# Startup reordering: split first x load, later parameter arithmetic, regrouped first attention tiles, shorter warm-up

A Trainium2 kernel in raw Bass, reviewed for correctness before it was run.

## The reference

~~~python
import numpy as np
import jax
import jax.numpy as jnp
def _softmax(x, axis=-1):
    return jax.nn.softmax(x, axis=axis)
def _gelu(x):
    return jax.nn.gelu(x, approximate=True)
def _silu(x):
    return jax.nn.silu(x)
def _sigmoid(x):
    return jax.nn.sigmoid(x)
def _layernorm(x, axis=-1, eps=1e-05):
    m = jnp.mean(x, axis=axis, keepdims=True)
    v = jnp.var(x, axis=axis, keepdims=True)
    return (x - m) / jnp.sqrt(v + eps)
def _scatter_add(tgt, idx, src, axis=0):
    return tgt.at[idx].add(src)
def _segment_sum(src, seg, n):
    return jax.ops.segment_sum(src, seg, n)
kernel_name = 'mk_flamingo_gated_d1_seqx_r4_43e1e3'
def setup_inputs(seed: int=0):
    np.random.seed(seed)
    _w = jnp.asarray
    def _rec_inputs():
        import jax
        import jax.numpy as jnp
        _rk = jax.random.key(seed)
        x = -0.000125 + 0.9999 * jax.random.normal(jax.random.fold_in(_rk, 1), (2, 512, 1024), jnp.float32)
        _lenS = 512 - jax.random.randint(jax.random.fold_in(_rk, 7), (2,), 0, max(1, 512 // 4) + 1, jnp.int32)
        _lenS2 = 1024 - jax.random.randint(jax.random.fold_in(_rk, 8), (2,), 0, max(1, 1024 // 4) + 1, jnp.int32)
        _ctx_4096P = jax.random.normal(jax.random.fold_in(_rk, 11), (2, 16, 1024), jnp.float32)
        _ctx_4096c = jax.random.dirichlet(jax.random.fold_in(_rk, 511), 0.3 * jnp.ones((16,), jnp.float32), (2, 1024))
        _ctx_4096t = jnp.einsum('bsk,bkd->bsd', _ctx_4096c, _ctx_4096P)
        _ctx_4096t = _ctx_4096t * jax.lax.rsqrt(jnp.mean(jnp.square(_ctx_4096t)) + 1e-12) * 0.953939
        ctx_4096 = -5.72187e-05 + 0.999849 * (_ctx_4096t + 0.3 * jax.random.normal(jax.random.fold_in(_rk, 611), (2, 1024, 1024), jnp.float32))
        _g = jax.random.normal(jax.random.fold_in(_rk, 9001), (2, 1), jnp.float32)
        _g = jnp.sign(_g) * jnp.maximum(jnp.abs(_g), 1.0) + (_g == 0) * 1.0
        g_xattn = _g[0]
        g_ffn = _g[1]
        return (x, ctx_4096, g_xattn, g_ffn)
    x, ctx_4096, g_xattn, g_ffn = _rec_inputs()
    def _L0_xattn_setup():
        import jax, jax.numpy as jnp
        import numpy as np
        QMIN = 0.0
        QMAX = 255.0
        def fake_quant(x, scale, zp):
            s = scale.reshape(())
            z = zp.reshape(())
            q = jnp.clip(jnp.round(x / s + z), QMIN, QMAX)
            return (q - z) * s
        key = jax.random.key(seed)
        k1, k2 = jax.random.split(key)
        B, M, K, N = (4, 512, 1024, 1024)
        x1 = jax.random.normal(k1, (B, M, K), dtype=jnp.float32)
        x2 = jax.random.normal(k2, (B, K, N), dtype=jnp.float32)
        x1_scale = jnp.full((1,), 8.0 / 255.0, dtype=jnp.float32)
        x1_zp = jnp.full((1,), 128.0, dtype=jnp.float32)
        x2_scale = jnp.full((1,), 8.0 / 255.0, dtype=jnp.float32)
        x2_zp = jnp.full((1,), 128.0, dtype=jnp.float32)
        return {'x1': x1, 'x2': x2, 'x1_scale': x1_scale, 'x1_zp': x1_zp, 'x2_scale': x2_scale, 'x2_zp': x2_zp}
    _L0_xattn_all = _L0_xattn_setup()
    _L0_xattn_in = {k: v for k, v in _L0_xattn_all.items() if k in ('x1_scale', 'x1_zp', 'x2_scale', 'x2_zp')}
    del _L0_xattn_all
    def _L0_ffn_setup():
        import jax, jax.numpy as jnp
        import numpy as np
        def _simulate_fp8_e4m3(w):
            return w.astype(jnp.float8_e4m3fn).astype(jnp.float32)
        key = jax.random.key(seed)
        k_x, k_w, k_s, k_b = jax.random.split(key, 4)
        B, S, D_in, D_out = (4, 512, 1024, 1024)
        x = jax.random.normal(k_x, (B, S, D_in), dtype=jnp.bfloat16)
        w_real = jax.random.normal(k_w, (D_out, D_in), dtype=jnp.float32) * 0.02
        weight_scale = jnp.array([0.001], dtype=jnp.float32)
        weight = _simulate_fp8_e4m3(w_real / weight_scale)
        bias = jax.random.normal(k_b, (D_out,), dtype=jnp.float32) * 0.02
        return {'x': x, 'weight': weight, 'weight_scale': weight_scale, 'bias': bias}
    _L0_ffn_all = _L0_ffn_setup()
    _L0_ffn_in = {k: v for k, v in _L0_ffn_all.items() if k in ('weight', 'weight_scale', 'bias')}
    del _L0_ffn_all
    return {'x': x, 'ctx_4096': ctx_4096, 'g_xattn': g_xattn, 'g_ffn': g_ffn, 'L0_xattn_x1_scale': _L0_xattn_in['x1_scale'], 'L0_xattn_x1_zp': _L0_xattn_in['x1_zp'], 'L0_xattn_x2_scale': _L0_xattn_in['x2_scale'], 'L0_xattn_x2_zp': _L0_xattn_in['x2_zp'], 'L0_ffn_weight': _L0_ffn_in['weight'], 'L0_ffn_weight_scale': _L0_ffn_in['weight_scale'], 'L0_ffn_bias': _L0_ffn_in['bias']}
def reference(x, ctx_4096, g_xattn, g_ffn, L0_xattn_x1_scale, L0_xattn_x1_zp, L0_xattn_x2_scale, L0_xattn_x2_zp, L0_ffn_weight, L0_ffn_weight_scale, L0_ffn_bias):
    import jax
    import jax.numpy as jnp
    def _L0_xattn_ref(x1, x2, x1_scale, x1_zp, x2_scale, x2_zp):
        import jax, jax.numpy as jnp
        import numpy as np
        QMIN = 0.0
        QMAX = 255.0
        def fake_quant(x, scale, zp):
            s = scale.reshape(())
            z = zp.reshape(())
            q = jnp.clip(jnp.round(x / s + z), QMIN, QMAX)
            return (q - z) * s
        q1 = fake_quant(x1, x1_scale, x1_zp)
        q2 = fake_quant(x2, x2_scale, x2_zp)
        return jnp.matmul(q1, q2)
    def _L0_ffn_ref(x, weight, weight_scale, bias):
        import jax, jax.numpy as jnp
        import numpy as np
        def _simulate_fp8_e4m3(w):
            return w.astype(jnp.float8_e4m3fn).astype(jnp.float32)
        out_dtype = x.dtype
        w_deq = (weight * weight_scale).astype(out_dtype)
        out = jnp.einsum('bsi,oi->bso', x, w_deq)
        out = out + bias.astype(out_dtype)
        return out.astype(out_dtype)
    x = x + jnp.tanh(g_xattn[0]) * _L0_xattn_ref(_layernorm(x, axis=-1), ctx_4096, L0_xattn_x1_scale, L0_xattn_x1_zp, L0_xattn_x2_scale, L0_xattn_x2_zp)
    x = x + jnp.tanh(g_ffn[0]) * _L0_ffn_ref(_layernorm(x, axis=-1), L0_ffn_weight, L0_ffn_weight_scale, L0_ffn_bias)
    return x
_drawn_inputs = setup_inputs
def setup_inputs(seed=0):
    import zlib
    import numpy as np
    out = dict(_drawn_inputs(seed))
    spreads = {}
    factors = {'L0_ffn_bias': 64.0}
    for name, (base, spread) in spreads.items():
        noise = np.random.default_rng([zlib.crc32(name.encode()), seed]).standard_normal(out[name].shape)
        drawn = base * np.exp(spread * noise) if base else spread * noise
        out[name] = jnp.asarray(drawn.astype(out[name].dtype))
    for name, factor in factors.items():
        out[name] = (out[name] * factor).astype(out[name].dtype)
    return out
~~~

## The kernel before

This version passed the check below.

~~~python
import concourse.bass as bass
from concourse import mybir
from contextlib import ExitStack
def gated_quant_matmul_ffn_kernel(nc, x, ctx_kv, w_t, bias, params, out):
    fp32, bf16, fp16, u8 = mybir.dt.float32, mybir.dt.bfloat16, mybir.dt.float16, mybir.dt.uint8
    ALU = mybir.AluOpType
    ACT = mybir.ActivationFunctionType
    P = 128
    BATCH, SEQ, D = x.shape
    KT = D // P
    TPB = SEQ // P
    NT = BATCH * TPB
    HB = 512
    NH = D // HB
    KH = KT // NH
    EPS = 1e-5
    RING = 4
    SPLIT = 4
    DVE_CTX = 4
    LOOP = range(2, NT - 2)
    WARM = (90, 12)
    LIFT = 2.0 ** 10
    x_rows = x.rearrange("b (t p) d -> (b t) p d", p=P)
    out_rows = out.rearrange("b (t p) d -> (b t) p d", p=P)
    ctx_rows = ctx_kv.rearrange("b (k p) n -> b k p n", p=P)
    w_rows = w_t.rearrange("(k p) n -> k p n", p=P)
    def half(h):
        return slice(h * HB, (h + 1) * HB)
    def u8_count(b, k):
        return KT * b + k + 1 - (1 if (b, k) >= (0, DVE_CTX) else 0)
    def slot(t):
        return bass.ds(t, 1)
    def k_half(rows, h):
        return rows[:, h * KH:(h + 1) * KH, :].rearrange("p k m -> p (k m)")
    stack = ExitStack()
    with stack:
        def sb(name, shape, dt):
            return stack.enter_context(nc.sbuf_tensor(name, shape, dt))
        def pb(name, shape, dt):
            return stack.enter_context(nc.psum_tensor(name, shape, dt))
        def sem(name):
            return stack.enter_context(nc.semaphore(name))
        y = sb("y", [P, NT, D], fp32)
        x_u8 = sb("x_u8", [P, 2, D], u8)
        x_q = sb("x_q", [P, 2, D], bf16)
        norm = sb("norm", [P, D], fp32)
        ctx_raw = sb("ctx_raw", [P, KT, D], fp32)
        ctx_u8 = sb("ctx_u8", [P, RING, D], u8)
        ctx_q = sb("ctx_q", [P, KT, D], bf16)
        w_raw = sb("w_raw", [P, KT, D], fp32)
        w16 = sb("w16", [P, KT, D], fp16)
        aT = sb("aT", [P, NT, KT, P], bf16)
        n_hi = sb("n_hi", [P, NT, KT, P], fp16)
        n_lo = sb("n_lo", [P, NT, KT, P], fp16)
        bias_g = sb("bias_g", [P, D], fp32)
        ident = sb("ident", [P, P], fp32)
        ident_bf = sb("ident_bf", [P, P], bf16)
        par = sb("par", [P, 7], fp32)
        g1, g2, scale1, scale2, zero1, zero2, ws = (par[:, i:i + 1] for i in range(7))
        tanh_g = sb("tanh_g", [P, 2], fp32)
        inv2 = sb("inv2", [P, 1], fp32)
        nzero2 = sb("nzero2", [P, 1], fp32)
        scale1_sq = sb("scale1_sq", [P, 1], fp32)
        scale_product = sb("scale_product", [P, 1], fp32)
        att_unit = sb("att_unit", [P, 1], fp32)
        ffn_unit = sb("ffn_unit", [P, 1], fp32)
        neg_half = sb("neg_half", [P, 1], fp32)
        x_stats = sb("x_stats", [P, NT, NH, 6], fp32)
        x_mv = sb("x_mv", [P, NT, 2], fp32)
        x_var = sb("x_var", [P, NT], fp32)
        x_alpha = sb("x_alpha", [P, NT], fp32)
        x_gamma = sb("x_gamma", [P, NT], fp32)
        y_stats = sb("y_stats", [P, 2, NH, 6], fp32)
        y_mv = sb("y_mv", [P, 2, 2], fp32)
        y_var = sb("y_var", [P, 2], fp32)
        y_alpha = sb("y_alpha", [P, 2], fp32)
        ones_col = sb("ones_col", [P, 1], fp32)
        zeros_u8 = sb("zeros_u8", [P, 2], u8)
        w_differs = sb("w_differs", [P, 4, D], u8)
        inexact = sb("inexact", [P, KT + 2], fp32)
        inexact_sum = sb("inexact_sum", [1, 1], mybir.dt.int32)
        rowsT = sb("rowsT", [P, D], fp32)
        att_bank, ffn_bank, yT_bank = pb("att_bank", [P, D], fp32), pb("ffn_bank", [P, D], fp32), pb("yT_bank", [P, D], fp32)
        xT_bank = pb("xT_bank", [P, 2, D], bf16)
        first_banks = (att_bank, yT_bank, ffn_bank)
        params_in, bias_in = sem("params_in"), sem("bias_in")
        x_in = [sem(f"x_in{i}") for i in range(NT)]
        ctx_in = [sem(f"ctx_in{i}") for i in range(KT)]
        w_in = [sem(f"w_in{i}") for i in range(KT)]
        out_written = sem("out_written")
        pool_const, ident_ready = sem("pool_const"), sem("ident_ready")
        tanh_ready, par_chain, par_ready = sem("tanh_ready"), sem("par_chain"), sem("par_ready")
        bias_ready = sem("bias_ready")
        x_stats_ready, x_mv_ready, x_var_ready = sem("x_stats_ready"), sem("x_mv_ready"), sem("x_var_ready")
        x_alpha_ready, x_gamma_ready = sem("x_alpha_ready"), sem("x_gamma_ready")
        x_u8_ready, x_q_ready, xT_ready, aT_ready = sem("x_u8_ready"), sem("x_q_ready"), sem("xT_ready"), sem("aT_ready")
        ctx_u8_dve = sem("ctx_u8_dve")
        ctx_u8_ready, ctx_q_pool, ctx_q_dve = sem("ctx_u8_ready"), sem("ctx_q_pool"), sem("ctx_q_dve")
        w16_pool, w16_act = sem("w16_pool"), sem("w16_act")
        att_done, y_ready, y_stats_ready, y_mv_ready = sem("att_done"), sem("y_ready"), sem("y_stats_ready"), sem("y_mv_ready")
        y_var_ready = sem("y_var_ready")
        y_alpha_ready, norm_ready, yT_ready = sem("y_alpha_ready"), sem("norm_ready"), sem("yT_ready")
        hi_ready, lo_ready, y_bias_ready = sem("hi_ready"), sem("lo_ready"), sem("y_bias_ready")
        ffn_done, out_ready = sem("ffn_done"), sem("out_ready")
        zeros_checked, w_checked = sem("zeros_checked"), sem("w_checked")
        inexact_counted, inexact_ready = sem("inexact_counted"), sem("inexact_ready")
        gen_x_in, gen_ctx_in, gen_out_written = sem("gen_x_in"), sem("gen_ctx_in"), sem("gen_out_written")
        gen_ctx_u8_ready, gen_ctx_ready, gen_x_u8_ready = sem("gen_ctx_u8_ready"), sem("gen_ctx_ready"), sem("gen_x_u8_ready")
        gen_norm_ready, gen_normT_ready, gen_rowsT_ready = sem("gen_norm_ready"), sem("gen_normT_ready"), sem("gen_rowsT_ready")
        gen_att_done, gen_y_ready, gen_stats_ready = sem("gen_att_done"), sem("gen_y_ready"), sem("gen_stats_ready")
        gen_mv_ready, gen_var_ready, gen_alpha_ready = sem("gen_mv_ready"), sem("gen_var_ready"), sem("gen_alpha_ready")
        gen_bias_ready, gen_ffn_done, gen_out_ready = sem("gen_bias_ready"), sem("gen_ffn_done"), sem("gen_out_ready")
        dve_gate = sem("dve_gate")
        def any_inexact(engine):
            engine.wait_ge(inexact_ready, 1)
            return engine.value_load(inexact_sum[0:1, 0:1]) > 0
        block = stack.enter_context(nc.Block())
        @block.sync
        def _(sp):
            def load_x(t):
                sp.dma_start(y[:, t, :], x_rows[t]).then_inc(x_in[t], 16)
            def load_ctx(b, k):
                if b == 1:
                    if k == DVE_CTX:
                        sp.wait_ge(ctx_u8_dve, 1)
                    else:
                        sp.wait_ge(ctx_u8_ready, u8_count(0, k))
                sp.dma_start(ctx_raw[:, k, :], ctx_rows[b, k]).then_inc(ctx_in[k], 16)
            sp.dma_start(par[:, :], params).then_inc(params_in, 16)
            load_x(0)
            load_x(1)
            load_ctx(0, 0)
            load_ctx(0, 1)
            load_x(2)
            for k in range(2, KT - 2):
                load_ctx(0, k)
            load_x(3)
            for k in range(KT - 2, KT):
                load_ctx(0, k)
            for k in range(KT):
                sp.dma_start(w_raw[:, k, :], w_rows[k]).then_inc(w_in[k], 16)
            sp.dma_start(bias_g[:, :], bias.partition_broadcast(P)).then_inc(bias_in, 16)
            for k in range(KH):
                load_ctx(1, k)
            load_x(TPB)
            for k in range(KH, KT):
                load_ctx(1, k)
            for t in range(TPB + 1, NT):
                load_x(t)
            with sp.Fori(0, NT) as t:
                for h in range(NH):
                    sp.wait_ge(out_ready, NH * t + h + 1)
                    sp.dma_start(out_rows[t][:, half(h)], y[:, t, half(h)]).then_inc(out_written, 16)
            general = any_inexact(sp)
            sp.wait_ge(out_written, 16 * NT * NH)
            with sp.If(general):
                sp.dma_start(y[:, :, :], x_rows.rearrange("t p d -> p t d")).then_inc(gen_x_in, 16)
                for b in range(BATCH):
                    if b > 0:
                        sp.wait_ge(gen_att_done, TPB * b)
                    sp.dma_start(ctx_raw[:, :, :], ctx_rows[b].rearrange("k p n -> p k n")).then_inc(gen_ctx_in, 16)
                with sp.Fori(0, NT) as t:
                    sp.wait_ge(gen_out_ready, t + 1)
                    sp.dma_start(out_rows[t], y[:, t, :]).then_inc(gen_out_written, 16)
                sp.wait_ge(gen_out_written, 16 * NT)
        @block.gpsimd
        def _(pool):
            nc.gpsimd.memset(neg_half[:, :], -0.5).then_inc(pool_const, 1)
            nc.gpsimd.memset(ones_col[:, :], 1.0).then_inc(pool_const, 1)
            nc.gpsimd.memset(ident[:, :], 0.0).then_inc(pool_const, 1)
            pool.wait_ge(pool_const, 3)
            nc.gpsimd.affine_select(out=ident[:, :], in_=ident[:, :], compare_op=ALU.not_equal, fill=1.0, base=0,
                                    pattern=[[-1, P]], channel_multiplier=1).then_inc(pool_const, 1)
            pool.wait_ge(pool_const, 4)
            nc.gpsimd.tensor_copy(ident_bf[:, :], ident[:, :]).then_inc(ident_ready, 1)
            def x_root(t):
                pool.wait_ge(x_var_ready, t + 1)
                nc.gpsimd.tensor_tensor(x_alpha[:, t:t + 1], x_var[:, t:t + 1], neg_half[:, :],
                                        ALU.pow).then_inc(x_alpha_ready, 1)
            def y_root(t, s):
                pool.wait_ge(y_var_ready, t + 1)
                nc.gpsimd.tensor_tensor(y_alpha[:, s:s + 1], y_var[:, s:s + 1], neg_half[:, :],
                                        ALU.pow).then_inc(y_alpha_ready, 1)
            def centre_ctx(b, k):
                pool.wait_ge(ctx_u8_ready, u8_count(b, k))
                nc.gpsimd.tensor_scalar(ctx_q[:, k, :], ctx_u8[:, k % RING, :], nzero2[:, :], 1.0, ALU.add,
                                        ALU.mult).then_inc(ctx_q_pool, 1)
            def cast_w(k):
                pool.wait_ge(w_in[k], 16)
                nc.gpsimd.tensor_scalar(w16[:, k, :], w_raw[:, k, :], 1.0, 1.0, ALU.mult,
                                        ALU.mult).then_inc(w16_pool, 1)
            def add_bias(t):
                pool.wait_ge(norm_ready, t + 1)
                nc.gpsimd.tensor_tensor(y[:, t, :], y[:, t, :], bias_g[:, :], ALU.add).then_inc(y_bias_ready, 1)
            pool.wait_ge(par_ready, 1)
            x_root(0)
            x_root(1)
            centre_ctx(0, 0)
            centre_ctx(0, 1)
            x_root(2)
            centre_ctx(0, 2)
            centre_ctx(0, 3)
            x_root(3)
            for k in range(3):
                cast_w(k)
            y_root(0, 0)
            cast_w(3)
            cast_w(4)
            cast_w(5)
            y_root(1, 1)
            pool.wait_ge(bias_in, 16)
            nc.gpsimd.tensor_scalar(bias_g[:, :], bias_g[:, :], tanh_g[:, 1:2], 1.0, ALU.mult,
                                    ALU.mult).then_inc(bias_ready, 1)
            pool.wait_ge(bias_ready, 1)
            add_bias(0)
            pool.wait_ge(att_done, TPB)
            centre_ctx(1, 0)
            y_root(2, 0)
            centre_ctx(1, 1)
            add_bias(1)
            centre_ctx(1, 2)
            centre_ctx(1, 3)
            y_root(3, 1)
            centre_ctx(1, 4)
            x_root(TPB)
            centre_ctx(1, 5)
            centre_ctx(1, 6)
            add_bias(2)
            centre_ctx(1, 7)
            x_root(TPB + 1)
            add_bias(3)
            y_root(TPB, 0)
            x_root(TPB + 2)
            x_root(TPB + 3)
            with pool.Fori(LOOP.start + 1, LOOP.stop) as t:
                add_bias(t + 1)
                y_root(t + 2, 0)
            add_bias(NT - 1)
            with pool.If(any_inexact(pool)):
                with pool.Fori(0, NT) as t:
                    pool.wait_ge(gen_var_ready, t + 1)
                    nc.gpsimd.tensor_tensor(y_alpha[:, 0:1], y_var[:, 0:1], neg_half[:, :],
                                            ALU.pow).then_inc(gen_alpha_ready, 1)
        @block.scalar
        def _(act):
            act.wait_ge(params_in, 16)
            nc.scalar.activation(tanh_g[:, :], par[:, 0:2], ACT.Tanh).then_inc(tanh_ready, 1)
            def quantise_ctx(b, k):
                act.wait_ge(ctx_in[k], 16 * (b + 1))
                if b == 0 and k >= RING:
                    act.wait_ge(ctx_q_pool, k - RING + 1)
                if b == 1 and k < RING:
                    act.wait_ge(ctx_q_dve, k + 1)
                if b == 1 and k >= RING:
                    act.wait_ge(ctx_q_pool, SPLIT + k - RING + 1)
                nc.scalar.activation(ctx_u8[:, k % RING, :], ctx_raw[:, k, :], ACT.Identity, bias=zero2,
                                     scale=inv2[:, :]).then_inc(ctx_u8_ready, 1)
            def cast_w(k):
                act.wait_ge(w_in[k], 16)
                nc.scalar.copy(w16[:, k, :], w_raw[:, k, :]).then_inc(w16_act, 1)
            def keep_xT(t, s):
                act.wait_ge(xT_ready, t + 1)
                nc.scalar.copy(aT[:, t, :, :].rearrange("p k m -> p (k m)"), xT_bank[:, s, :]).then_inc(aT_ready, 1)
            def keep_high(t):
                for h in range(NH):
                    act.wait_ge(yT_ready, NH * t + h + 1)
                    nc.scalar.copy(k_half(n_hi[:, t], h), yT_bank[:, half(h)]).then_inc(hi_ready, 1)
            act.wait_ge(par_ready, 1)
            quantise_ctx(0, 0)
            quantise_ctx(0, 1)
            keep_xT(0, 0)
            quantise_ctx(0, 2)
            keep_xT(1, 1)
            quantise_ctx(0, 3)
            keep_xT(2, 0)
            for k in range(DVE_CTX + 1, KT):
                quantise_ctx(0, k)
            keep_xT(3, 1)
            keep_high(0)
            cast_w(6)
            cast_w(7)
            quantise_ctx(1, 0)
            keep_high(1)
            for k in range(1, KT - 2):
                quantise_ctx(1, k)
            keep_high(2)
            for k in range(KT - 2, KT):
                quantise_ctx(1, k)
            with act.Fori(LOOP.start, LOOP.stop) as t:
                keep_high(t + 1)
                keep_xT(t + 2, 0)
            keep_high(NT - 1)
        @block.vector
        def _(dve):
            dve.wait_ge(params_in, 16)
            nc.vector.reciprocal(inv2[:, :], scale2).then_inc(par_chain, 1)
            nc.vector.tensor_tensor(scale_product[:, :], scale1, scale2, ALU.mult).then_inc(par_chain, 1)
            nc.vector.tensor_tensor(scale1_sq[:, :], scale1, scale1, ALU.mult).then_inc(par_chain, 1)
            nc.vector.tensor_scalar(nzero2[:, :], zero2, -1.0, None, ALU.mult).then_inc(par_chain, 1)
            dve.wait_ge(tanh_ready, 1)
            dve.wait_ge(par_chain, 4)
            nc.vector.tensor_tensor(att_unit[:, :], scale_product[:, :], tanh_g[:, 0:1], ALU.mult).then_inc(par_chain, 1)
            nc.vector.tensor_scalar(ffn_unit[:, :], tanh_g[:, 1:2], ws, 1.0 / LIFT, ALU.mult,
                                    ALU.mult).then_inc(par_ready, 1)
            def x_statistics(t):
                dve.wait_ge(x_in[t], 16)
                for h in range(NH):
                    nc.vector.bn_stats(x_stats[:, t, h, :], y[:, t, half(h)]).then_inc(x_stats_ready, 1)
                dve.wait_ge(x_stats_ready, NH * (t + 1))
                nc.vector.bn_aggr(x_mv[:, t, :], x_stats[:, t, :, :].rearrange("p h s -> p (h s)")).then_inc(x_mv_ready, 1)
                dve.wait_ge(x_mv_ready, t + 1)
                nc.vector.tensor_scalar(x_var[:, t:t + 1], x_mv[:, t, 1:2], EPS, scale1_sq[:, :], ALU.add,
                                        ALU.mult).then_inc(x_var_ready, 1)
            def x_shift(t):
                dve.wait_ge(x_alpha_ready, t + 1)
                nc.vector.tensor_scalar(x_gamma[:, t:t + 1], x_mv[:, t, 0:1], x_alpha[:, t:t + 1], zero1, ALU.mult,
                                        ALU.subtract).then_inc(x_gamma_ready, 1)
            def quantise_x(t, s):
                dve.wait_ge(x_gamma_ready, t + 1)
                nc.vector.tensor_scalar(x_u8[:, s, :], y[:, t, :], x_alpha[:, slot(t)], x_gamma[:, slot(t)], ALU.mult,
                                        ALU.subtract).then_inc(x_u8_ready, 1)
            def centre_x(t, s):
                dve.wait_ge(x_u8_ready, t + 1)
                nc.vector.tensor_scalar(x_q[:, s, :], x_u8[:, s, :], zero1, None, ALU.subtract).then_inc(x_q_ready, 1)
            def quantise_ctx(k):
                dve.wait_ge(ctx_in[k], 16)
                dve.wait_ge(ctx_q_pool, k - RING + 1)
                nc.vector.tensor_scalar(ctx_u8[:, k % RING, :], ctx_raw[:, k, :], inv2[:, :], zero2, ALU.mult,
                                        ALU.add).then_inc(ctx_u8_dve, 1)
            def centre_ctx(k):
                if k == DVE_CTX:
                    dve.wait_ge(ctx_u8_dve, 1)
                else:
                    dve.wait_ge(ctx_u8_ready, u8_count(0, k))
                nc.vector.tensor_scalar(ctx_q[:, k, :], ctx_u8[:, k % RING, :], zero2, None,
                                        ALU.subtract).then_inc(ctx_q_dve, 1)
            def add_attention(t, bank, halves=range(NH)):
                dve.wait_ge(att_done, t + 1)
                for h in halves:
                    nc.vector.scalar_tensor_tensor(out=y[:, t, half(h)], in0=bank[:, half(h)], scalar=att_unit[:, :],
                                                   in1=y[:, t, half(h)], op0=ALU.mult, op1=ALU.add).then_inc(y_ready, 1)
            def y_variance(s):
                return nc.vector.tensor_scalar(y_var[:, s:s + 1], y_mv[:, s, 1:2], EPS, LIFT ** -2, ALU.add, ALU.mult)
            def y_statistics(t, s):
                for h in range(NH):
                    dve.wait_ge(y_ready, NH * t + h + 1)
                    dve.sem_inc(dve_gate)
                    nc.vector.bn_stats(y_stats[:, s, h, :], y[:, t, half(h)]).then_inc(y_stats_ready, 1)
                dve.wait_ge(y_stats_ready, NH * t + NH)
                dve.sem_inc(dve_gate)
                nc.vector.bn_aggr(y_mv[:, s, :], y_stats[:, s, :, :].rearrange("p h s -> p (h s)")).then_inc(y_mv_ready, 1)
                dve.wait_ge(y_mv_ready, t + 1)
                y_variance(s).then_inc(y_var_ready, 1)
            def normalise(t, s, first=False):
                dve.wait_ge(y_alpha_ready, t + 1)
                if not first:
                    dve.wait_ge(yT_ready, NH * t)
                nc.vector.tensor_scalar(norm[:, :], y[:, t, :], y_mv[:, s, 0:1], y_alpha[:, s:s + 1], ALU.subtract,
                                        ALU.mult).then_inc(norm_ready, 1)
            def keep_low(t):
                for h in range(NH):
                    dve.wait_ge(hi_ready, NH * t + h + 1)
                    nc.vector.tensor_tensor(k_half(n_lo[:, t], h), yT_bank[:, half(h)], k_half(n_hi[:, t], h),
                                            ALU.subtract).then_inc(lo_ready, 1)
            def add_ffn(t, h):
                dve.wait_ge(y_bias_ready, t + 1)
                dve.wait_ge(ffn_done, NH * t + h + 1)
                nc.vector.scalar_tensor_tensor(out=y[:, t, half(h)], in0=ffn_bank[:, half(h)], scalar=ffn_unit[:, :],
                                               in1=y[:, t, half(h)], op0=ALU.mult, op1=ALU.add).then_inc(out_ready, 1)
            def check_zeros():
                zeros = par[:, 4:6]
                nc.vector.tensor_scalar(zeros_u8[:, :], zeros, 1.0, None, ALU.mult).then_inc(zeros_checked, 1)
                dve.wait_ge(zeros_checked, 1)
                nc.vector.tensor_tensor(inexact[:, KT:KT + 2], zeros_u8[:, :], zeros, ALU.not_equal).then_inc(zeros_checked, 1)
            def check_w(k, s):
                nc.vector.scalar_tensor_tensor(out=w_differs[:, s, :], in0=w16[:, k, :], scalar=1.0, in1=w_raw[:, k, :],
                                               op0=ALU.mult, op1=ALU.not_equal,
                                               accum_out=inexact[:, slot(k)]).then_inc(w_checked, 1)
            x_statistics(0)
            x_statistics(1)
            x_shift(0)
            quantise_x(0, 0)
            centre_x(0, 0)
            x_shift(1)
            quantise_x(1, 1)
            centre_x(1, 1)
            x_statistics(2)
            x_shift(2)
            quantise_x(2, 0)
            dve.wait_ge(xT_ready, 1)
            centre_x(2, 0)
            quantise_ctx(DVE_CTX)
            centre_ctx(4)
            x_statistics(3)
            centre_ctx(5)
            x_shift(3)
            quantise_x(3, 1)
            dve.wait_ge(xT_ready, 2)
            centre_x(3, 1)
            centre_ctx(6)
            centre_ctx(7)
            add_attention(0, first_banks[0])
            y_statistics(0, 0)
            add_attention(1, first_banks[1], (0,))
            normalise(0, 0, first=True)
            add_attention(1, first_banks[1], (1,))
            add_attention(2, first_banks[2])
            keep_low(0)
            y_statistics(1, 1)
            add_attention(3, att_bank)
            normalise(1, 1)
            y_statistics(2, 0)
            add_ffn(0, 0)
            keep_low(1)
            add_ffn(0, 1)
            normalise(2, 0)
            y_statistics(3, 1)
            add_ffn(1, 0)
            x_statistics(TPB)
            keep_low(2)
            add_ffn(1, 1)
            x_shift(TPB)
            quantise_x(TPB, 0)
            centre_x(TPB, 0)
            normalise(3, 1)
            x_statistics(TPB + 1)
            x_shift(TPB + 1)
            add_ffn(2, 0)
            keep_low(3)
            add_ffn(2, 1)
            def loop_step(t, before, beside):
                quantise_x(t + 2, 0)
                centre_x(t + 2, 0)
                before()
                add_attention(t + 1, att_bank)
                y_statistics(t + 1, 0)
                normalise(t + 1, 0)
                beside()
                add_ffn(t, 0)
                keep_low(t + 1)
                add_ffn(t, 1)
            loop_step(LOOP.start + 1, lambda: x_statistics(TPB + 2), lambda: x_statistics(TPB + 3))
            x_shift(TPB + 2)
            x_shift(TPB + 3)
            with dve.Fori(LOOP.start + 2, LOOP.stop) as t:
                loop_step(t, lambda: None, lambda: check_w(t - LOOP.start - 2, 0))
            check_zeros()
            check_w(2, 1)
            check_w(3, 2)
            add_attention(NT - 1, att_bank)
            y_statistics(NT - 1, 0)
            normalise(NT - 1, 0)
            check_w(4, 0)
            add_ffn(NT - 2, 0)
            keep_low(NT - 1)
            add_ffn(NT - 2, 1)
            check_w(KT - 3, 1)
            check_w(KT - 2, 2)
            check_w(KT - 1, 3)
            add_ffn(NT - 1, 0)
            dve.wait_ge(inexact_counted, 1)
            with nc.allow_low_precision(reason="counts are whole numbers"):
                nc.vector.tensor_reduce(inexact_sum[:, :], att_bank[0:1, 0:KT + 2], mybir.AxisListType.X,
                                        ALU.add).then_inc(inexact_ready, 1)
            add_ffn(NT - 1, 1)
            def gen_keep_rows(step):
                dve.wait_ge(gen_normT_ready, step)
                nc.vector.tensor_scalar(rowsT[:, :], yT_bank[:, :], 1.0, None, ALU.mult).then_inc(gen_rowsT_ready, 1)
            with dve.If(any_inexact(dve)):
                dve.wait_ge(gen_x_in, 16)
                with dve.Fori(0, BATCH) as b:
                    dve.wait_ge(gen_ctx_in, 16 * b + 16)
                    for k in range(KT):
                        nc.vector.tensor_scalar(ctx_u8[:, k % RING, :], ctx_raw[:, k, :], inv2[:, :], zero2, ALU.mult,
                                                ALU.add).then_inc(gen_ctx_u8_ready, 1)
                        dve.wait_ge(gen_ctx_u8_ready, KT * b + k + 1)
                        nc.vector.tensor_scalar(ctx_raw[:, k, :], ctx_u8[:, k % RING, :], zero2, None,
                                                ALU.subtract).then_inc(gen_ctx_ready, 1)
                    with dve.Fori(0, TPB) as i:
                        t = TPB * b + i
                        nc.vector.tensor_scalar(x_u8[:, 0, :], y[:, t, :], x_alpha[:, slot(t)], x_gamma[:, slot(t)],
                                                ALU.mult, ALU.subtract).then_inc(gen_x_u8_ready, 1)
                        dve.wait_ge(gen_x_u8_ready, t + 1)
                        nc.vector.tensor_scalar(norm[:, :], x_u8[:, 0, :], zero1, None,
                                                ALU.subtract).then_inc(gen_norm_ready, 1)
                        gen_keep_rows(2 * t + 1)
                        dve.wait_ge(gen_att_done, t + 1)
                        nc.vector.scalar_tensor_tensor(out=y[:, t, :], in0=att_bank[:, :], scalar=att_unit[:, :],
                                                       in1=y[:, t, :], op0=ALU.mult, op1=ALU.add).then_inc(gen_y_ready, 1)
                        dve.wait_ge(gen_y_ready, t + 1)
                        dve.sem_inc(dve_gate)
                        for h in range(NH):
                            nc.vector.bn_stats(y_stats[:, 0, h, :], y[:, t, half(h)]).then_inc(gen_stats_ready, 1)
                        dve.wait_ge(gen_stats_ready, NH * t + NH)
                        dve.sem_inc(dve_gate)
                        nc.vector.bn_aggr(y_mv[:, 0, :],
                                          y_stats[:, 0, :, :].rearrange("p h s -> p (h s)")).then_inc(gen_mv_ready, 1)
                        dve.wait_ge(gen_mv_ready, t + 1)
                        y_variance(0).then_inc(gen_var_ready, 1)
                        dve.wait_ge(gen_alpha_ready, t + 1)
                        nc.vector.tensor_scalar(norm[:, :], y[:, t, :], y_mv[:, 0, 0:1], y_alpha[:, 0:1], ALU.subtract,
                                                ALU.mult).then_inc(gen_norm_ready, 1)
                        gen_keep_rows(2 * t + 2)
                        nc.vector.tensor_tensor(y[:, t, :], y[:, t, :], bias_g[:, :], ALU.add).then_inc(gen_bias_ready, 1)
                        dve.wait_ge(gen_bias_ready, t + 1)
                        dve.wait_ge(gen_ffn_done, t + 1)
                        nc.vector.scalar_tensor_tensor(out=y[:, t, :], in0=ffn_bank[:, :], scalar=ffn_unit[:, :],
                                                       in1=y[:, t, :], op0=ALU.mult, op1=ALU.add).then_inc(gen_out_ready, 1)
        @block.tensor
        def _(pe):
            def transpose_x(t, s):
                pe.wait_ge(x_q_ready, t + 1)
                for k in range(KT):
                    cols = slice(k * P, (k + 1) * P)
                    last = nc.tensor.transpose(xT_bank[:, s, cols], x_q[:, s, cols], ident_bf[:, :])
                last.then_inc(xT_ready, 1)
            def transpose_y(t, first=False):
                pe.wait_ge(norm_ready, t + 1)
                for h in range(NH):
                    if first:
                        pe.wait_ge(y_ready, NH * 1 + h + 1)
                    else:
                        pe.wait_ge(lo_ready, NH * (t - 1) + h + 1)
                    for k in range(h * KH, (h + 1) * KH):
                        cols = slice(k * P, (k + 1) * P)
                        last = nc.tensor.transpose(yT_bank[:, cols], norm[:, cols], ident[:, :])
                    last.then_inc(yT_ready, 1)
            def attention_step(bank, t, k):
                for h in range(NH):
                    last = nc.tensor.matmul(bank[:, half(h)], aT[:, t, k, :], ctx_q[:, k, half(h)],
                                            start=(k == 0), stop=(k == KT - 1))
                return last
            def first_attention(tiles, k):
                for t in tiles:
                    last = attention_step(first_banks[t], t, k)
                    if k == KT - 1:
                        last.then_inc(att_done, 1)
            def attention(t, evicted):
                pe.wait_ge(aT_ready, t + 1)
                pe.wait_ge(y_ready, NH * evicted)
                for k in range(KT):
                    last = attention_step(att_bank, t, k)
                last.then_inc(att_done, 1)
            def ffn_product(part, t, h, k):
                return nc.tensor.matmul(ffn_bank[:, half(h)], part[:, t, k, :], w16[:, k, half(h)],
                                        start=(part is n_hi and k == 0), stop=(part is n_lo and k == KT - 1))
            def ffn_step(t, h, k):
                ffn_product(n_hi, t, h, k)
                return ffn_product(n_lo, t, h, k)
            def first_ffn():
                pe.wait_ge(y_ready, NH * 3)
                for k in range(0, 6, 2):
                    pe.wait_ge(hi_ready, k // KH + 1)
                    pe.wait_ge(w16_pool, k + 2)
                    for part in (n_hi, n_lo):
                        if part is n_lo:
                            pe.wait_ge(lo_ready, k // KH + 1)
                        for j in (k, k + 1):
                            for h in range(NH):
                                ffn_product(part, 0, h, j)
                pe.wait_ge(w16_act, 2)
                for h in range(NH):
                    for k in range(6, KT):
                        last = ffn_step(0, h, k)
                    last.then_inc(ffn_done, 1)
                    if h == 0:
                        transpose_y(1)
            def ffn(t, between):
                for h in range(NH):
                    pe.wait_ge(out_ready, NH * (t - 1) + h + 1)
                    for k in range(KT):
                        if h == 0 and k % KH == 0:
                            pe.wait_ge(lo_ready, NH * t + k // KH + 1)
                        if h == NH - 1 and k == KH:
                            between()
                        last = ffn_step(t, h, k)
                    last.then_inc(ffn_done, 1)
            pe.wait_ge(ident_ready, 1)
            def keep_warm(n):
                for _ in range(n):
                    nc.tensor.transpose(xT_bank[:, 1, 0:P], ident_bf[:, :], ident_bf[:, :])
            keep_warm(WARM[0])
            transpose_x(0, 0)
            keep_warm(WARM[1])
            pe.wait_ge(aT_ready, 1)
            for k in range(2):
                pe.wait_ge(ctx_q_pool, k + 1)
                first_attention((0,), k)
            transpose_x(1, 1)
            pe.wait_ge(aT_ready, 2)
            for k in range(2):
                first_attention((1,), k)
            pe.wait_ge(ctx_q_pool, 3)
            first_attention((0, 1), 2)
            transpose_x(2, 0)
            pe.wait_ge(ctx_q_pool, 4)
            first_attention((0, 1), 3)
            pe.wait_ge(aT_ready, 3)
            for k in range(4):
                first_attention((2,), k)
            pe.wait_ge(ctx_q_dve, 1)
            first_attention((0, 1, 2), 4)
            pe.wait_ge(ctx_q_dve, 2)
            first_attention((0, 1, 2), 5)
            transpose_x(3, 1)
            pe.wait_ge(ctx_q_dve, 3)
            first_attention((0,), 6)
            pe.wait_ge(ctx_q_dve, 4)
            first_attention((0,), 7)
            for t in (1, 2):
                for k in range(6, KT):
                    first_attention((t,), k)
            attention(3, 1)
            transpose_y(0, first=True)
            first_ffn()
            ffn(1, lambda: transpose_y(2))
            def between(t):
                transpose_y(t + 1)
                pe.wait_ge(aT_ready, t + 2)
                transpose_x(t + 2, 0)
            with pe.Fori(LOOP.start, LOOP.stop) as t:
                ffn(t, lambda: between(t))
                pe.wait_ge(ctx_q_pool, SPLIT + KT)
                attention(t + 2, t + 2)
            ffn(NT - 2, lambda: transpose_y(NT - 1))
            def count_inexact():
                pe.wait_ge(zeros_checked, 2)
                pe.wait_ge(w_checked, KT)
                pe.wait_ge(y_ready, NH * NT)
                nc.tensor.matmul(att_bank[0:1, 0:KT + 2], ones_col[:, :], inexact[:, :], start=True,
                                 stop=True).then_inc(inexact_counted, 1)
            ffn(NT - 1, count_inexact)
            def gen_transpose(step):
                pe.wait_ge(gen_norm_ready, step)
                for k in range(KT):
                    cols = slice(k * P, (k + 1) * P)
                    last = nc.tensor.transpose(yT_bank[:, cols], norm[:, cols], ident[:, :])
                last.then_inc(gen_normT_ready, 1)
            def gen_product(bank, right, step):
                pe.wait_ge(gen_rowsT_ready, step)
                for h in range(NH):
                    for k in range(KT):
                        last = nc.tensor.matmul(bank[:, half(h)], rowsT[:, k * P:(k + 1) * P], right[:, k, half(h)],
                                                start=(k == 0), stop=(k == KT - 1))
                return last
            with pe.If(any_inexact(pe)):
                with pe.Fori(0, BATCH) as b:
                    with pe.Fori(0, TPB) as i:
                        t = TPB * b + i
                        gen_transpose(2 * t + 1)
                        pe.wait_ge(gen_ctx_ready, KT * b + KT)
                        gen_product(att_bank, ctx_raw, 2 * t + 1).then_inc(gen_att_done, 1)
                        gen_transpose(2 * t + 2)
                        gen_product(ffn_bank, w_raw, 2 * t + 2).then_inc(gen_ffn_done, 1)
def kernel(x, ctx_4096, g_xattn, g_ffn, L0_xattn_x1_scale, L0_xattn_x1_zp, L0_xattn_x2_scale, L0_xattn_x2_zp,
           L0_ffn_weight, L0_ffn_weight_scale, L0_ffn_bias):
    import numpy as np
    import concourse.bacc as bacc
    from concourse.bass_utils import run_bass_kernel_spmd
    params = np.concatenate([np.asarray(a).reshape(1) for a in (
        g_xattn, g_ffn, L0_xattn_x1_scale, L0_xattn_x2_scale, L0_xattn_x1_zp, L0_xattn_x2_zp, L0_ffn_weight_scale)])
    arrays = {
        "x": np.ascontiguousarray(x),
        "ctx_kv": np.ascontiguousarray(ctx_4096),
        "w_t": np.ascontiguousarray(np.asarray(L0_ffn_weight).T),
        "bias": np.ascontiguousarray(np.asarray(L0_ffn_bias).reshape(1, -1)),
        "params": np.ascontiguousarray(np.broadcast_to(params, (128, params.shape[0]))),
    }
    nc = bacc.Bacc("TRN2", target_bir_lowering=False, num_devices=1)
    args = [nc.dram_tensor(n, a.shape, mybir.dt.from_np(a.dtype), kind="ExternalInput").ap() for n, a in arrays.items()]
    out = nc.dram_tensor("out", arrays["x"].shape, mybir.dt.float32, kind="ExternalOutput").ap()
    gated_quant_matmul_ffn_kernel(nc, *args, out)
    r = run_bass_kernel_spmd(nc, [arrays], core_ids=[0])
    return r.results[0]["out"]
~~~

## The change

The change shortens the time before the first useful matmul. Tile 0 of `x` now arrives first, in two halves on two semaphores, so its statistics start before the parameters are loaded. Only `scale1_sq` is computed inside `x_statistics(0)`; the other parameter arithmetic follows in `parameters()`. GpSimd computes the first two roots before waiting for `par_ready`. The last two context blocks are centred before tile 3, so TensorE finishes attention for tiles 0 to 2 before it transposes tile 3, and the warm-up drops to 70 transposes.

~~~diff
--- before.py
+++ after.py
@@ -17,9 +17,9 @@
     RING = 4
     SPLIT = 4
     DVE_CTX = 4
     LOOP = range(2, NT - 2)
-    WARM = (90, 12)
+    WARM = (70, 12)
     LIFT = 2.0 ** 10
     x_rows = x.rearrange("b (t p) d -> (b t) p d", p=P)
     out_rows = out.rearrange("b (t p) d -> (b t) p d", p=P)
     ctx_rows = ctx_kv.rearrange("b (k p) n -> b k p n", p=P)
@@ -83,8 +83,9 @@
         att_bank, ffn_bank, yT_bank = pb("att_bank", [P, D], fp32), pb("ffn_bank", [P, D], fp32), pb("yT_bank", [P, D], fp32)
         xT_bank = pb("xT_bank", [P, 2, D], bf16)
         first_banks = (att_bank, yT_bank, ffn_bank)
         params_in, bias_in = sem("params_in"), sem("bias_in")
+        first_half_in = sem("first_half_in")
         x_in = [sem(f"x_in{i}") for i in range(NT)]
         ctx_in = [sem(f"ctx_in{i}") for i in range(KT)]
         w_in = [sem(f"w_in{i}") for i in range(KT)]
         out_written = sem("out_written")
@@ -125,10 +126,11 @@
                         sp.wait_ge(ctx_u8_dve, 1)
                     else:
                         sp.wait_ge(ctx_u8_ready, u8_count(0, k))
                 sp.dma_start(ctx_raw[:, k, :], ctx_rows[b, k]).then_inc(ctx_in[k], 16)
+            for h in range(NH):
+                sp.dma_start(y[:, 0, half(h)], x_rows[0][:, half(h)]).then_inc(first_half_in if h == 0 else x_in[0], 16)
             sp.dma_start(par[:, :], params).then_inc(params_in, 16)
-            load_x(0)
             load_x(1)
             load_ctx(0, 0)
             load_ctx(0, 1)
             load_x(2)
@@ -191,11 +193,11 @@
                                         ALU.mult).then_inc(w16_pool, 1)
             def add_bias(t):
                 pool.wait_ge(norm_ready, t + 1)
                 nc.gpsimd.tensor_tensor(y[:, t, :], y[:, t, :], bias_g[:, :], ALU.add).then_inc(y_bias_ready, 1)
-            pool.wait_ge(par_ready, 1)
             x_root(0)
             x_root(1)
+            pool.wait_ge(par_ready, 1)
             centre_ctx(0, 0)
             centre_ctx(0, 1)
             x_root(2)
             centre_ctx(0, 2)
@@ -291,22 +293,28 @@
                 keep_xT(t + 2, 0)
             keep_high(NT - 1)
         @block.vector
         def _(dve):
-            dve.wait_ge(params_in, 16)
-            nc.vector.reciprocal(inv2[:, :], scale2).then_inc(par_chain, 1)
-            nc.vector.tensor_tensor(scale_product[:, :], scale1, scale2, ALU.mult).then_inc(par_chain, 1)
-            nc.vector.tensor_tensor(scale1_sq[:, :], scale1, scale1, ALU.mult).then_inc(par_chain, 1)
-            nc.vector.tensor_scalar(nzero2[:, :], zero2, -1.0, None, ALU.mult).then_inc(par_chain, 1)
-            dve.wait_ge(tanh_ready, 1)
-            dve.wait_ge(par_chain, 4)
-            nc.vector.tensor_tensor(att_unit[:, :], scale_product[:, :], tanh_g[:, 0:1], ALU.mult).then_inc(par_chain, 1)
-            nc.vector.tensor_scalar(ffn_unit[:, :], tanh_g[:, 1:2], ws, 1.0 / LIFT, ALU.mult,
-                                    ALU.mult).then_inc(par_ready, 1)
+            def parameters():
+                nc.vector.reciprocal(inv2[:, :], scale2).then_inc(par_chain, 1)
+                nc.vector.tensor_tensor(scale_product[:, :], scale1, scale2, ALU.mult).then_inc(par_chain, 1)
+                nc.vector.tensor_scalar(nzero2[:, :], zero2, -1.0, None, ALU.mult).then_inc(par_chain, 1)
+                dve.wait_ge(tanh_ready, 1)
+                dve.wait_ge(par_chain, 4)
+                nc.vector.tensor_tensor(att_unit[:, :], scale_product[:, :], tanh_g[:, 0:1],
+                                        ALU.mult).then_inc(par_chain, 1)
+                nc.vector.tensor_scalar(ffn_unit[:, :], tanh_g[:, 1:2], ws, 1.0 / LIFT, ALU.mult,
+                                        ALU.mult).then_inc(par_ready, 1)
             def x_statistics(t):
-                dve.wait_ge(x_in[t], 16)
-                for h in range(NH):
+                for h in range(NH):
+                    if t == 0 and h == 0:
+                        dve.wait_ge(first_half_in, 16)
+                    else:
+                        dve.wait_ge(x_in[t], 16)
                     nc.vector.bn_stats(x_stats[:, t, h, :], y[:, t, half(h)]).then_inc(x_stats_ready, 1)
+                if t == 0:
+                    dve.wait_ge(params_in, 16)
+                    nc.vector.tensor_tensor(scale1_sq[:, :], scale1, scale1, ALU.mult).then_inc(par_chain, 1)
                 dve.wait_ge(x_stats_ready, NH * (t + 1))
                 nc.vector.bn_aggr(x_mv[:, t, :], x_stats[:, t, :, :].rearrange("p h s -> p (h s)")).then_inc(x_mv_ready, 1)
                 dve.wait_ge(x_mv_ready, t + 1)
                 nc.vector.tensor_scalar(x_var[:, t:t + 1], x_mv[:, t, 1:2], EPS, scale1_sq[:, :], ALU.add,
@@ -376,8 +384,9 @@
                 nc.vector.scalar_tensor_tensor(out=w_differs[:, s, :], in0=w16[:, k, :], scalar=1.0, in1=w_raw[:, k, :],
                                                op0=ALU.mult, op1=ALU.not_equal,
                                                accum_out=inexact[:, slot(k)]).then_inc(w_checked, 1)
             x_statistics(0)
+            parameters()
             x_statistics(1)
             x_shift(0)
             quantise_x(0, 0)
             centre_x(0, 0)
@@ -394,12 +403,12 @@
             x_statistics(3)
             centre_ctx(5)
             x_shift(3)
             quantise_x(3, 1)
+            centre_ctx(6)
+            centre_ctx(7)
             dve.wait_ge(xT_ready, 2)
             centre_x(3, 1)
-            centre_ctx(6)
-            centre_ctx(7)
             add_attention(0, first_banks[0])
             y_statistics(0, 0)
             add_attention(1, first_banks[1], (0,))
             normalise(0, 0, first=True)
@@ -601,16 +610,13 @@
             pe.wait_ge(ctx_q_dve, 1)
             first_attention((0, 1, 2), 4)
             pe.wait_ge(ctx_q_dve, 2)
             first_attention((0, 1, 2), 5)
+            pe.wait_ge(ctx_q_dve, 3)
+            first_attention((0, 1, 2), 6)
+            pe.wait_ge(ctx_q_dve, 4)
+            first_attention((0, 1, 2), 7)
             transpose_x(3, 1)
-            pe.wait_ge(ctx_q_dve, 3)
-            first_attention((0,), 6)
-            pe.wait_ge(ctx_q_dve, 4)
-            first_attention((0,), 7)
-            for t in (1, 2):
-                for k in range(6, KT):
-                    first_attention((t,), k)
             attention(3, 1)
             transpose_y(0, first=True)
             first_ffn()
             ffn(1, lambda: transpose_y(2))
~~~

## The check

The check is the build for the chip, then a run in the instruction-level simulator with its race detector on. The run must end, and the outputs must be finite and agree with the reference within bounds. The ways it can end:

A. it passes
B. a data race: two accesses to the same memory (SBUF, PSUM or DRAM) that nothing orders, a PSUM bank conflict among them
C. a semaphore race: a wait that different increments can meet, or an increment or clear that is not ordered with a wait and can change what the wait sees
D. deadlock or hang: instructions wait on each other for ever, whether the build finds the cycle, the simulator stops, or the run times out
E. NaN or inf turns up in an output or on the way
F. wrong values: finite, but they differ from the reference by more than the check allows
G. a read of memory that was never written or still holds another tile's data, or an access out of bounds
H. the build refuses the kernel: no space, an operand or instruction that the hardware rules do not allow, or a check of the builder such as low-precision accumulation
I. the chip stops the program with an error

## The review, before the run

**`scale1_sq`, the place deserving least trust.** The old kernel reached `x_statistics(0)` after `dve.wait_ge(par_chain, 4)`. Now `scale1_sq` is written after the two `bn_stats`. It is read as a pointer scalar in the `x_var` instruction, with no wait on `par_chain` between. VectorE does not make a bare same-engine read-after-write safe; the Trainium skill (VectorE: DVE Perf Modes) reports stale `[P,1]` scalars between consecutive ops.

Here `bn_aggr` is issued after `scale1_sq`, and `dve.wait_ge(x_mv_ready, t + 1)` waits for it to complete. VectorE is a FIFO, so that completion covers `scale1_sq`.

The passing version already depends on the same rule. `att_unit` raises `par_chain` to 5, which nobody waits for. Its reader `add_attention` is ordered only through the later `ffn_unit` and `par_ready`. For tiles 1 and up, the wait for `par_chain` 4 in `parameters()` covers `scale1_sq` directly.

**`par_chain` count.** `scale1_sq` gives 1, `reciprocal` 2, `scale_product` 3 and `nzero2` 4. The wait for 4 therefore needs all four, and `att_unit` follows it. All increments come from VectorE.

**Split load.** Half 0 raises `first_half_in` by 16 and half 1 raises `x_in[0]` by 16. The two transfers write disjoint columns and share no semaphore. `bn_stats` for each half waits for its own semaphore. `quantise_x(0, 0)` reads the whole row on VectorE after both waits. Nothing else waits on `x_in[0]`. Every call to `x_statistics` has a Python integer, so `t == 0` is a build-time test; for other tiles the second wait is merely redundant.

**Parameters.** VectorE waits for `params_in` before reading `scale1`, and everything in `parameters()` follows. `tanh_ready` comes from ScalarE's first instruction, which needs only `params_in`.

**GpSimd.** `x_root(0)` and `x_root(1)` read `x_var` behind `x_var_ready` and `neg_half` behind `pool_const`. Neither needs `par_ready`. `centre_ctx`, which needs `nzero2`, stays behind that wait. VectorE reaches `x_var_ready` 2 without needing GpSimd, so there is no cycle.

**Context blocks 6 and 7.** `u8_count(0, 6)` is 6 and `u8_count(0, 7)` is 7. ScalarE produces blocks 0, 1, 2, 3, 5, 6, 7, so the counts match. ScalarE quantises block 7 before `keep_xT(3, 1)`, so it does not wait for the moved transpose. Its ring waits, `ctx_q_pool` 2 to 4, are met before GpSimd reaches `x_root(3)`. `ctx_q_dve` still rises in the order 4, 5, 6, 7.

**TensorE order.** `first_attention((0, 1, 2), 6)` and block 7 wait for `ctx_q_dve` 3 and 4, which VectorE now gives before `centre_x(3, 1)`. `aT_ready` 3 was already waited for. `att_done` still rises for tiles 0, 1, 2 in that order. Then `transpose_x(3, 1)` needs `x_q_ready` 4, which needs `xT_ready` 2 and VectorE's work before it, with GpSimd's `x_root(3)` and ScalarE's blocks 6 and 7 behind that. `attention(3, 1)` needs `aT_ready` 4 and `y_ready` 2. No cycle appears.

**Reuse of buffers.** `centre_x(3, 1)` overwrites `x_q` slot 1 behind `dve.wait_ge(xT_ready, 2)`, which still stands directly in front. `transpose_x(3, 1)` overwrites `xT_bank` slot 1 after TensorE waited for `aT_ready` 2. The warm-up writes slot 1 long before any read.

**PSUM.** Each `xT_bank` slot is 1024 bf16 values, exactly one 2 KiB bank. The three attention accumulators use separate bank pairs, each half with its own `start` at k 0. VectorE drains `att_bank` while TensorE fills `yT_bank` and `ffn_bank`. `attention(3, 1)` waits for `y_ready` 2, `transpose_y(0)` for 3 and 4, and `first_ffn` for 6, as before.

**Numerics and resources.** The arithmetic and each accumulator's k order are unchanged. One semaphore is added to about 84. Fewer warm-up transposes affect speed only.

Chances: A 93%, B 3%, C 1%, D 1%, E 0.5%, F 0.5%, G 0.5%, H 0.4%, I 0.1%.

Forecast: A.

## The result

The version passed the check.

## Which parts matter

Each of these was run through the same check:

- the change without its part at lines 129 to 198 (from `sp.dma_start(par[:, :], params).then_inc(params_in, 16)`) of the kernel before: deadlocked ("DeadlockException: Deadlock detected! / simulate(): machine quiescent with 48 timeline(s) still parked — deadlock: /   core 0 I-1027: parked on DeviceAcquire { device: Engine { engine: PE, component: WAIT_STAGE }, role: OTHER, parts: DeviceParts { mask: 65535, mode: 0 } }")
- the change without its part at lines 398 to 612 (from `dve.wait_ge(xT_ready, 2)`) of the kernel before: passed the check

## Why

**The split load.** `then_inc(first_half_in if h == 0 else x_in[0], 16)` gives each half of tile 0 its own semaphore. VectorE waits for `first_half_in` before the first `bn_stats` and for `x_in[0]` before the second. `quantise_x(0, 0)`, which reads the whole row, comes after both waits on the same engine.

Had both halves incremented `x_in[0]`, a wait for 16 could have been met by a mixture of the two transfers. The Trainium skill (DMA: Bandwidth & Descriptors) describes that hazard for two transfers in flight on one semaphore. That variant was not run.

**What the deadlocked run shows.** The variant without the part at lines 129 to 198 restores `load_x(0)`, so `x_in[0]` still receives 16 but nothing increments `first_half_in`. In code order the waiter is VectorE's first instruction, `dve.wait_ge(first_half_in, 16)`, and the increment it needs exists nowhere.

By the code, `x_var_ready`, `par_ready` and `x_q_ready` then never rise. ScalarE stops at `act.wait_ge(par_ready, 1)` after its Tanh. TensorE stops at the wait in `transpose_x(0, 0)` after the warm-up. The message names a parked TensorE instruction, which fits a victim downstream, but it does not name the semaphore.

The same part also moves `pool.wait_ge(par_ready, 1)`. With GpSimd's old order, `par_ready` comes from `parameters()`, which stands before `x_shift(0)`, VectorE's first wait on GpSimd. That move alone makes no cycle by the code. It was not run separately.

**`scale1_sq`.** It is written in `x_statistics(0)` and read as a pointer scalar two VectorE instructions later, with no wait on `par_chain` between. `bn_aggr` is issued after it, and `dve.wait_ge(x_mv_ready, t + 1)` waits for `bn_aggr`. In-order completion on VectorE then covers the scalar, and the passing run shows that the race detector accepts this.

Had the multiply been placed after the `x_mv_ready` wait, it would have stood directly in front of its reader with nothing to order the two (not run).

**`par_chain`.** `scale1_sq`, `reciprocal`, `scale_product` and `nzero2` make exactly 4 before `dve.wait_ge(par_chain, 4)`. Had `scale1_sq` lost its increment when it moved, the count would have stopped at 3. `att_unit`, which supplies the next one, stands behind the wait, so VectorE would have hung (not run).

**GpSimd's early roots.** `x_root(0)` and `x_root(1)` read `x_var` and `neg_half`. The first is covered by `x_var_ready`, the second by the `pool_const` waits. `centre_ctx`, which reads `nzero2`, stays behind `par_ready`.

**The regrouped attention.** TensorE now waits for `ctx_q_dve` 3 and 4 before `transpose_x(3, 1)`. VectorE supplies them from `ctx_u8_ready` 6 and 7. ScalarE's loop over blocks 5 to 7 stands before `keep_xT(3, 1)`, so ScalarE does not need tile 3's transpose to supply them.

Had `keep_xT(3, 1)` stood before block 7 in ScalarE's stream, there would have been a cycle: ScalarE on TensorE's transpose, TensorE on VectorE's block 7, VectorE on ScalarE (not run). The guard `dve.wait_ge(xT_ready, 2)` travelled with `centre_x(3, 1)`, which overwrites `x_q` slot 1.

The variant without the part at lines 398 to 612 passed. Either order of this section therefore passes the check, and the rest of the change does not depend on the new one.

**What is not settled.** No run removes the `x_mv_ready` wait, moves GpSimd's wait alone, or restores only one engine's half of the regrouping. Nothing shown measures time.

## On a chip

The pass says nothing about whether 70 warm-up transposes suffice or the earlier start saves time on a chip; no timing is shown. The ordering of `scale1_sq` rests on the code, where `bn_aggr` and a wait for it stand between write and read. It also rests on the Trainium skill (VectorE: DVE Perf Modes), which reports that a semaphore or one intervening VectorE instruction removes the stale same-engine read on trn2.

## The review in hindsight

The forecast was right. The deciding step was to take the missing `par_chain` wait seriously and then close it with "`bn_aggr` is issued after `scale1_sq`", together with the wait on `x_mv_ready`. Counting `par_chain` to 4 without `att_unit`, and checking that ScalarE quantises block 7 before `keep_xT(3, 1)`, closed two possible hangs.

One supporting remark was loose. The review says of `att_unit` that its reader "is ordered only through the later `ffn_unit` and `par_ready`". That path exists, since GpSimd and ScalarE wait for `par_ready` and VectorE later waits for them, but it is not the only one. VectorE itself waits for later instructions of its own, such as those behind `x_stats_ready`, before `add_attention`. The comparison still holds, because in-order completion carries both cases.

## What to carry to other kernels

When a load is split and its pieces are waited for separately, give each piece its own semaphore and check that every new wait has an increment somewhere: with the old load and GpSimd's old order restored and VectorE's waits kept, this kernel deadlocked, and the message named a parked TensorE instruction. When one instruction is moved out of a counted chain, recount which increments stand before the wait. Then find the wait that now lies between the moved write and its first reader, and check that it covers that write.
